# A change to a kernel

A Trainium2 kernel in raw Bass. Each change is traced through the code before it is run; then its result is given, and at the end why.

## The inputs

From the reference program:

~~~python
kernel_name = 'mk_vit_tower_cls_d1_tok_img256_r4_778c12'
~~~

The reference program's inputs, by name, type and shape:

~~~text
x: float32 [32, 1, 224, 224]
cls_tok: float32 [1, 1, 64]
L0_tok_W: float32 [64, 49]
L0_tok_b: float32 [64]
L0_tok_pos: float32 [1, 1024, 64]
L0_attn_dt: float32 [64, 16]
L0_attn_B_w: float32 [16, 64]
L0_attn_C_w: float32 [64, 16]
L0_attn_conv_w: float32 [64, 1, 4]
L0_attn_conv_b: float32 [64]
L0_attn_in_w: float32 [128, 64]
L0_attn_in_b: float32 [128]
L0_attn_out_w: float32 [64, 64]
L0_attn_out_b: float32 [64]
L0_attn_gamma: float32 [64]
L0_attn_beta: float32 [64]
L0_ffn_ln1_w: float32 [64]
L0_ffn_ln2_w: float32 [64]
L0_ffn_wq: float32 [64, 64]
L0_ffn_wk: float32 [32, 64]
L0_ffn_wv: float32 [32, 64]
L0_ffn_wo: float32 [64, 64]
L0_ffn_router_w: float32 [8, 64]
L0_ffn_w1: float32 [8, 170, 64]
L0_ffn_w2: float32 [8, 64, 170]
L0_ffn_w3: float32 [8, 170, 64]
~~~

## The kernel

This version passes the check below. Parts that the changes do not touch are left out, as marked.

~~~python
from contextlib import ExitStack
import concourse.bass as bass
from concourse import mybir
F32 = mybir.dt.float32
BF16 = mybir.dt.bfloat16
F16 = mybir.dt.float16
ALU = mybir.AluOpType
ACT = mybir.ActivationFunctionType
AX_X = mybir.AxisListType.X
P = 128
D = 64
IMG, PATCH = 224, 7
GRID = IMG // PATCH
PIX = PATCH * PATCH
L = GRID * GRID
T = L + 1
TP = T + 1
THIRD = TP // 3
STATE = 16
TAPS = 4
NH, NKV, HD = 4, 2, 16
# ... lines 22 to 30 left out
    kind, e = UNITS[i]
    return e if kind == "e" else NE + e
def unit_rows(i):
    kind, e = UNITS[i]
# ... lines 35 to 43 left out
C_IDENT = 0
C_MEAN = C_IDENT + P
# ... lines 46 to 58 left out
def shape_constants():
# ... lines 60 to 63 left out
    c[:, C_IDENT:C_IDENT + P] = eye
# ... lines 65 to 71 left out
    c[:, C_MASK_K:C_MASK_K + P] = np.where(later.T, MASKED, 0)
# ... lines 73 to 80 left out
    cos, sin = np.cos(freqs).T, np.sin(freqs).T
# ... lines 82 to 96 left out
EARLY, EARLY_END = columns(("vec", 32), ("tok_w", P), ("mean", P), ("pos", TP), ("in_r", P), ("in_p", P),
                           ("dt_w", P), ("b_w", P), ("c_w", P), ("out_w", P))
# ... lines 99 to 101 left out
def lay_out(a):
# ... lines 103 to 113 left out
    laid = {"patches": np.ascontiguousarray(x.reshape(images // 2, 2 * PIX, L))}
# ... lines 115 to 117 left out
    single = {"tok_b": a["L0_tok_b"], "in_b_p": a["L0_attn_in_b"][:D], "in_b_r": a["L0_attn_in_b"][D:],
              "conv_b": a["L0_attn_conv_b"], "out_b": a["L0_attn_out_b"], "gamma": a["L0_attn_gamma"],
              "beta": a["L0_attn_beta"], "ln1": a["L0_ffn_ln1_w"], "ln2": a["L0_ffn_ln2_w"]}
    single.update({f"tap{t}": a["L0_attn_conv_w"][:, 0, t] for t in range(TAPS)})
# ... lines 122 to 127 left out
    put(early, "tok_w", both(a["L0_tok_W"].T))
    put(early, "in_p", both(a["L0_attn_in_w"][:D].T))
    put(early, "in_r", both(a["L0_attn_in_w"][D:].T))
    put(early, "out_w", both(a["L0_attn_out_w"].T))
    for j in range(4):
        put(early, "dt_w", both(a["L0_attn_dt"]), 0, 2 * STATE * j)
        put(early, "b_w", both(a["L0_attn_B_w"].T), 0, 2 * STATE * j)
        put(early, "c_w", both(a["L0_attn_C_w"].T), 2 * STATE * j)
    for b in range(2):
        put(early, "pos", a["cls_tok"].reshape(D, 1), D * b)
        put(early, "pos", a["L0_tok_pos"][0].T, D * b, 1)
# ... lines 139 to 141 left out
    put(late, "qk_w", qk.T)
    put(late, "qk_swapped", qk[swap].T)
    put(late, "v_w", a["L0_ffn_wv"].T)
    for h in range(NH):
        put(late, "o_w", a["L0_ffn_wo"][:, HD * h:HD * (h + 1)].T, 32 * h)
    put(late, "router", both(a["L0_ffn_router_w"].T))
    w2 = a["L0_ffn_w2"]
    for q, places in enumerate(DOWN_LEFT):
        for b, (j, e) in enumerate(places):
            put(late, "w2", w2[2 * q + b, :, :FULL].T, 0, q * P + D * b)
            put(late, "w2", w2[e, :, FULL:].T, LEFT * j, (PAIRS + q) * P + D * b)
    for name in ("w1", "w3"):
        w, raw = a["L0_ffn_" + name], np.zeros((P, SLOTS * P), np.float32)
        for u in range(2):
            for e in range(NE):
                raw[D * u:D * (u + 1), e * P:(e + 1) * P] = w[e, :FULL].T
            for i, experts in enumerate(LEFTOVERS):
                for j, e in enumerate(experts):
                    at = (NE + i) * P + LEFT * j
                    raw[D * u:D * (u + 1), at:at + LEFT] = w[e, FULL:].T
# ... lines 162 to 165 left out
VEC = ["tok_b", "in_b_p", "in_b_r", "conv_b", "out_b", "gamma", "beta", "ln1", "ln2",
       "tap0", "tap1", "tap2", "tap3", "ln_eps", "rms_eps", "bn_a", "bn_b", "eps_product"]
class Chip:
    def __init__(self, nc, ctx, images):
# ... lines 170 to 180 left out
        self.out_w = self.part("early", "out_w")
# ... lines 182 to 206 left out
    def const(self, at, n=P):
        return self.consts[:, at:at + n]
    def v(self, name):
        i = VEC.index(name)
        return self.vec[:, i:i + 1]
QUAD = 4
XP_RING, H_RING, GATE_RING_M, CONV_RING, O_RING, PATCH_RING = 2, 3, 8, 7, 3, 4
FIRST_AT = {-2: range(1, 4), -1: range(4, 8), 0: range(8, 15), 1: range(15, 20), 2: range(20, 27)}
def mix_order(pairs):
    order = []
    for s in range(-2, pairs + QUAD + 1):
# ... lines 218 to 220 left out
        step = [("embed", s + 2), ("mean", s + 1), ("scale", s)]
        step += {0: [("decay", g)], 2: [("c", p + 2), ("out", p), ("out", p + 1), ("gated", p + 2), ("gated", p + 3),
                     ("take_out", p), ("take_out", p + 1)],
                 3: [("out", p + 2), ("out", p + 3), ("take_out", p + 2), ("take_out", p + 3)]}.get(back, [])
        step += [("res", s), ("xp", s), ("var", s + 1)]
        step += [("states", g)] if back == 1 else []
        step.append(("conv", s - 1))
# ... lines 228 to 230 left out
        order += [("first", n) for n in FIRST_AT.get(s, ())]
    return order
FIRST_PRODUCTS = (1, 4, 8, 10, 15, 17, 20, 22)
def mix_slots(pairs):
    products = []
    for kind, x in mix_order(pairs):
        if kind in ("embed", "mean", "res", "xp", "var", "decay", "out"):
            products.append((kind, x))
        elif kind == "scan":
            products.append(("b", x))
        elif kind == "c":
            products += [("c", x), ("c", x + 1)]
        elif kind == "first" and x in FIRST_PRODUCTS:
            products.append((kind, x))
    slot = {key: u % 4 for u, key in enumerate(products)}
    earlier = {key: products[u - 4] if u >= 4 else None for u, key in enumerate(products)}
    return slot, earlier
def mix(nc, chip, dram, images):
    pairs = images // 2
    h_dram, o_dram = dram["h"], dram["mixed"]
    order = mix_order(pairs)
    slot, earlier = mix_slots(pairs)
    with ExitStack() as ctx:
        def sem(name):
            return ctx.enter_context(nc.semaphore(name))
        def ring(name, n, cols=L):
            return [ctx.enter_context(nc.sbuf_tensor(f"{name}{k}", [P, cols], F32)) for k in range(n)]
        patches, h, xc, sq = ring("patches", PATCH_RING), ring("h", H_RING, TP), ring("xc", H_RING), ring("sq", 2)
        xp, gate, xconv = ring("xp", XP_RING, T + TAPS - 1), ring("gate", GATE_RING_M), ring("xconv", CONV_RING)
        o = ring("o", O_RING, TP)
        decay, scan, = ring("decay", 1)[0], ring("scan", 1)[0]
        states = ring("states", 1, T)[0]
        single = ring("single", 1, 16)[0]
        one, f_xc, f_sq, f_gate, f_xp, f_conv, f_decay, f_y, f_o, f_h = (single[:, i:i + 1] for i in range(10))
        ones = bass.AP(single, 0, [[16, P], [0, L]])
        early_loaded, late_loaded = sem("early_loaded"), sem("late_loaded")
        rest_loaded = sem("rest_loaded")
        patches_loaded = [sem(f"patches_loaded{k}") for k in range(PATCH_RING)]
        h_stored = [sem(f"h_stored{k}") for k in range(H_RING)]
# ... lines 270 to 276 stand in the diff
        N_PRESET = 1 + XP_RING + 2 * H_RING + O_RING
        def halves(ap):
            return ap.rearrange("p (c n) -> p c n", c=2)
        def product(key):
            return chip.psum[:, 2 * slot[key]:2 * slot[key] + 2, :]
        def one_column(n):
            return chip.bank[2 * slot["first", n]][:, 0:1]
        block = ctx.enter_context(nc.Block())
        @block.sync
        def _(sp):
            def load(p):
                sp.dma_start(patches[p % PATCH_RING][0:2 * PIX, :], dram["patches"][p])\
                  .then_inc(patches_loaded[p % PATCH_RING], 16)
            sp.dma_start(chip.early[:, 0:EARLY_FIRST], dram["early_weights"][:, 0:EARLY_FIRST]).then_inc(early_loaded, 16)
            load(0)
            sp.dma_start(chip.early[:, EARLY_FIRST:], dram["early_weights"][:, EARLY_FIRST:]).then_inc(rest_loaded, 16)
            for p in range(1, PATCH_RING):
                load(p)
            sp.dma_start(chip.late[:, :], dram["late_weights"]).then_inc(late_loaded, 16)
            sp.dma_start(chip.consts[:, :], dram["shape_consts"]).then_inc(late_loaded, 16)
            for kind, p in order:
                if kind == "embed":
                    sp.wait_ge(s["h_ready"], p + 1)
                    sp.dma_start(bass.AP(h_dram.tensor, p * (2 * D * TP), [[TP, P], [1, TP]]), h[p % H_RING][:, :])\
                      .then_inc(h_stored[p % H_RING], 16)
                    if p + PATCH_RING < pairs:
                        sp.wait_ge(s["embed_ready"], p + 1)
# ... lines 304 to 309 stand in the diff
                sp.wait_ge(h_stored[k], 16 * len(range(k, pairs, H_RING)))
            for k in range(O_RING):
                sp.wait_ge(o_stored[k], 16 * len(range(k, pairs, O_RING)))
            sp.wait_ge(late_loaded, 32)
        @block.gpsimd
        def _(pool):
            pool.memset(one, 1.0).then_inc(preset, 1)
            for k in range(XP_RING):
                pool.memset(xp[k][:, 0:TAPS - 1], 0.0).then_inc(preset, 1)
            for k in range(H_RING):
                pool.memset(h[k][:, T:TP], 0.0).then_inc(preset, 1)
            for k in range(O_RING):
                pool.memset(o[k][:, T:TP], 0.0).then_inc(preset, 1)
            pool.wait_ge(early_loaded, 16)
            for k in range(H_RING):
                pool.tensor_copy(h[k][:, 0:1], chip.pos[:, 0:1]).then_inc(preset, 1)
        @block.scalar
        def _(act):
            act.wait_ge(early_loaded, 16)
            for kind, x in order:
                if kind == "mean":
                    act.wait_ge(s["xc_ready"], x + 1)
                    if x >= 2:
                        act.wait_ge(s["u_ready"], x - 1)
                    act.activation(sq[x % 2][:, :], xc[x % H_RING][:, :], ACT.Square).then_inc(s["sq_ready"], 1)
                elif kind == "var":
                    act.wait_ge(s["var_ready"], x + 1)
                    act.activation(halves(sq[x % 2][:, :]), product(("var", x)), ACT.Ln, bias=chip.v("ln_eps"))\
                       .then_inc(s["log_ready"], 1)
                    act.wait_ge(s["log_ready"], x + 1)
                    act.activation(sq[x % 2][:, :], sq[x % 2][:, :], ACT.Exp, scale=-0.5).then_inc(s["rstd_ready"], 1)
                elif kind == "res":
                    act.wait_ge(s["res_ready"], x + 1)
                    if x >= GATE_RING_M:
                        act.wait_ge(s["out_ready"], x - GATE_RING_M + 1)
                    act.activation(halves(gate[x % GATE_RING_M][:, :]), product(("res", x)), ACT.Silu,
                                   bias=chip.v("in_b_r")).then_inc(s["gate_ready"], 1)
                elif kind == "xp":
                    act.wait_ge(s["xp_summed"], x + 1)
                    act.wait_ge(preset, N_PRESET)
                    if x >= XP_RING:
# ... lines 351 to 356 stand in the diff
                        act.wait_ge(s["carried_ready"], x)
                    act.activation(halves(decay[:, :]), product(("decay", x)), ACT.Exp).then_inc(s["decay_ready"], 1)
                elif kind == "first" and x in (3, 5, 6, 9, 11, 16):
                    act.wait_ge(first, x - 1)
                    if x == 3:
                        ins = act.activation(f_sq, f_xc, ACT.Square)
                    elif x == 5:
                        ins = act.activation(f_sq, one_column(4), ACT.Ln, bias=chip.v("ln_eps"))
                    elif x == 6:
                        ins = act.activation(f_sq, f_sq, ACT.Exp, scale=-0.5)
                    elif x == 9:
                        ins = act.activation(f_gate, one_column(8), ACT.Silu, bias=chip.v("in_b_r"))
                    elif x == 11:
                        ins = act.activation(f_xp, one_column(10), ACT.Identity, bias=chip.v("in_b_p"))
                    else:
                        ins = act.activation(f_decay, one_column(15), ACT.Exp)
                    ins.then_inc(first, 1)
        @block.vector
        def _(dve):
            dve.wait_ge(early_loaded, 16)
            dve.tensor_scalar(chip.pos[:, 1:T], chip.pos[:, 1:T], chip.v("tok_b"), None, ALU.add).then_inc(posed, 1)
            dve.wait_ge(posed, 1)
            dve.wait_ge(preset, N_PRESET)
            for kind, x in order:
                if kind == "embed":
                    to = h[x % H_RING][:, 1:T]
                    dve.wait_ge(s["embed_ready"], x + 1)
                    if x >= H_RING:
                        dve.wait_ge(h_stored[x % H_RING], 16 * (x // H_RING))
                    dve.tensor_tensor(halves(to), product(("embed", x)), halves(chip.pos[:, 1:T]), ALU.add)\
                       .then_inc(s["h_ready"], 1)
                elif kind == "mean":
                    dve.wait_ge(s["mean_ready"], x + 1)
                    if x >= H_RING:
                        dve.wait_ge(s["xp_summed"], x - H_RING + 1)
                    dve.tensor_tensor(halves(xc[x % H_RING][:, :]), halves(h[x % H_RING][:, 1:T]),
                                      product(("mean", x)), ALU.subtract).then_inc(s["xc_ready"], 1)
                elif kind == "scale":
                    dve.wait_ge(s["rstd_ready"], x + 1)
                    dve.tensor_tensor(xc[x % H_RING][:, :], xc[x % H_RING][:, :], sq[x % 2][:, :], ALU.mult)\
# ... lines 397 to 408 stand in the diff
                elif kind == "scan":
                    dve.wait_ge(s["decay_ready"], x + 1)
                    dve.wait_ge(first, 18)
                    dve.tensor_tensor_scan(scan[:, :], decay[:, :], ones, f_decay, ALU.mult, ALU.mult)\
                       .then_inc(s["scan_ready"], 1)
                    dve.wait_ge(s["b_ready"], x + 1)
                    dve.wait_ge(s["scan_ready"], x + 1)
                    dve.tensor_tensor(halves(scan[:, :]), halves(scan[:, :]), product(("b", x)), ALU.mult)\
                       .then_inc(s["bx_ready"], 1)
                    dve.wait_ge(s["bx_ready"], x + 1)
                    dve.tensor_tensor_scan(states[:, 1:], ones, scan[:, :], states[:, 0:1], ALU.mult, ALU.add)\
                       .then_inc(s["states_ready"], 1)
                elif kind == "states":
                    dve.wait_ge(s["states_ready"], x + 1)
                    dve.tensor_tensor(scan[:, :], states[:, 0:L], decay[:, :], ALU.mult).then_inc(s["carried_ready"], 1)
                    dve.wait_ge(s["carried_ready"], x + 1)
                    dve.tensor_tensor(states[:, 1:], states[:, 1:], scan[:, :], ALU.subtract).then_inc(s["y_ready"], 1)
                elif kind == "gated":
                    dve.wait_ge(s["c_ready"], x + 1)
                    dve.wait_ge(s["gate_ready"], x + 1)
                    g = gate[x % GATE_RING_M][:, :]
# ... lines 430 to 443 stand in the diff
                        ins = dve.bn_stats(chip.stats[:, at:at + 6], to[:, c * THIRD:min((c + 1) * THIRD, T)])
                    ins.then_inc(s["stats_ready"], 1)
                elif kind == "first" and x in (2, 7, 12, 13, 14, 18, 19, 21, 23, 24, 25, 26):
                    dve.wait_ge(first, x - 1)
                    if x == 2:
                        ins = dve.tensor_tensor(f_xc, chip.pos[:, 0:1], one_column(1), ALU.subtract)
                    elif x == 7:
                        ins = dve.tensor_tensor(f_xc, f_xc, f_sq, ALU.mult)
                    elif x == 12:
                        ins = dve.tensor_scalar(f_conv, f_xp, chip.v("tap3"), chip.v("conv_b"), ALU.mult, ALU.add)
                    elif x in (13, 14):
                        ins = dve.tensor_copy(xp[x - 13][:, TAPS - 1:TAPS], f_xp)
                    elif x == 18:
                        ins = dve.tensor_tensor(states[:, 0:1], one_column(17), f_decay, ALU.mult)
                    elif x == 19:
                        ins = dve.tensor_copy(f_y, one_column(17))
                    elif x == 21:
                        ins = dve.tensor_tensor(f_gate, f_gate, one_column(20), ALU.mult)
                    elif x == 23:
                        ins = dve.scalar_tensor_tensor(f_o, one_column(22), chip.v("out_b"), f_conv, ALU.add, ALU.add)
                    else:
                        ins = dve.tensor_copy(o[x - 24][:, 0:1], f_o)
                    ins.then_inc(first, 1)
        @block.tensor
        def _(pe):
            read_by = {"embed": "h_ready", "mean": "xc_ready", "var": "log_ready", "res": "gate_ready",
                       "xp": "xp_ready", "decay": "decay_ready", "b": "bx_ready", "c": "g_ready", "out": "o_ready"}
            first_read = {1: 2, 4: 5, 8: 9, 10: 11, 15: 16, 17: 19, 20: 21, 22: 23}
            def slot_free(key):
                if earlier[key] is not None:
                    kind, x = earlier[key]
                    if kind == "first":
                        pe.wait_ge(first, first_read[x])
                    else:
                        pe.wait_ge(s[read_by[kind]], x + 1)
            def whole(key, w, x):
                to = product(key)
                for c in range(2):
                    ins = pe.matmul(to[:, c, :], w, x[:, c * 512:(c + 1) * 512], start=True, stop=True)
                return ins
            def by_columns(key, w, g):
                to = product(key)
                for c in range(2):
                    for j in range(QUAD):
                        rows = slice(32 * j, 32 * (j + 1))
                        x = xconv[(QUAD * g + j) % CONV_RING]
# ... lines 490 to 493 left out
            for kind, x in order:
                if kind == "embed":
                    pe.wait_ge(patches_loaded[x % PATCH_RING], 16 * (x // PATCH_RING + 1))
                    slot_free((kind, x))
                    whole((kind, x), chip.tok_w[0:2 * PIX], patches[x % PATCH_RING][0:2 * PIX, :])\
                        .then_inc(s["embed_ready"], 1)
                elif kind == "mean":
                    pe.wait_ge(s["h_ready"], x + 1)
                    slot_free((kind, x))
                    whole((kind, x), chip.mean, h[x % H_RING][:, 1:T]).then_inc(s["mean_ready"], 1)
                elif kind == "var":
                    pe.wait_ge(s["sq_ready"], x + 1)
                    slot_free((kind, x))
                    whole((kind, x), chip.mean, sq[x % 2][:, :]).then_inc(s["var_ready"], 1)
                elif kind == "res":
                    pe.wait_ge(s["u_ready"], x + 1)
                    pe.wait_ge(rest_loaded, 16)
                    slot_free((kind, x))
                    whole((kind, x), chip.in_r, xc[x % H_RING][:, :]).then_inc(s["res_ready"], 1)
                elif kind == "xp":
                    pe.wait_ge(s["u_ready"], x + 1)
                    slot_free((kind, x))
                    whole((kind, x), chip.in_p, xc[x % H_RING][:, :]).then_inc(s["xp_summed"], 1)
                elif kind == "decay":
                    pe.wait_ge(s["xconv_ready"], QUAD * (x + 1))
                    slot_free((kind, x))
                    by_columns((kind, x), chip.dt_w, x).then_inc(s["dt_ready"], 1)
                elif kind == "scan":
                    pe.wait_ge(s["xconv_ready"], QUAD * (x + 1))
                    slot_free(("b", x))
                    by_columns(("b", x), chip.b_w, x).then_inc(s["b_ready"], 1)
                elif kind == "c":
                    pe.wait_ge(s["y_ready"], x // QUAD + 1)
                    slot_free(("c", x))
                    slot_free(("c", x + 1))
                    for c in range(2):
                        for p in (x, x + 1):
                            rows = slice(32 * (p % QUAD), 32 * (p % QUAD + 1))
                            ins = pe.matmul(product(("c", p))[:, c, :], chip.c_w[rows],
                                            states[rows, 1 + c * 512:1 + (c + 1) * 512], start=True, stop=True)
                            if c == 1:
                                ins.then_inc(s["c_ready"], 1)
# ... lines 536 to 542 stand in the diff
                              20: (chip.c_w[0:2 * STATE], f_y[0:2 * STATE]), 22: (chip.out_w, f_gate)}[x]
                    pe.wait_ge(first, x - 1)
                    if x >= 8:
                        pe.wait_ge(rest_loaded, 16)
                    slot_free((kind, x))
                    pe.matmul(one_column(x), w, got, start=True, stop=True).then_inc(first, 1)
def normalize(nc, chip, dram, images):
    turns = images // 4
    with ExitStack() as ctx:
        counts = []
        def sem(name):
            counts.append(ctx.enter_context(nc.semaphore(name)))
            return counts[-1]
        def two(name):
            return [ctx.enter_context(nc.sbuf_tensor(f"{name}{k}", [P, TP], F32)) for k in range(2)]
        def small(name, cols):
            return ctx.enter_context(nc.sbuf_tensor(name, [P, cols], F32))
        mixed, h_in, h, xc, sq, rstd, both_norms, z, hn = (
            two("n_" + x) for x in ("mixed", "h_in", "h", "xc", "sq", "rstd", "both_norms", "z", "hn"))
        own, both, spread, var = small("own", 2), small("both", 1), small("spread", 1), small("var", 1)
        rows_of = [small(f"rows_of_w{k}", SLOTS * P) for k in (1, 3)]
        ones = small("ones_row", P)
        largest, smallest, scale, peak, diag = (small(x, n) for x, n in (
            ("largest", 2), ("smallest", 2), ("scale", 2), ("peak", 1), ("diag", 2)))
        loaded = [sem("n_loaded0"), sem("n_loaded1")]
        stored = [sem("n_stored0"), sem("n_stored1")]
        tail_stored = sem("tail_stored")
        batch = sem("batch")
        batch_summed = sem("batch_summed")
        batch_power = sem("batch_power")
        rows_loaded, cleared, prepared, peaks = sem("rows_loaded"), sem("n_cleared"), sem("prepared"), sem("peaks")
        names = """scaled_ready h_ready mean_ready xc_ready sq_ready var_ready log_ready rstd_ready
            log2_ready norms_ready z_ready hn_ready""".split()
        s = {name: sem("n_" + name) for name in names}
        bank = chip.bank
        start_counts(nc, counts)
        block = ctx.enter_context(nc.Block())
        def rows(name, image):
            return bass.AP(dram[name].tensor, image * (D * TP), [[TP, P], [1, TP]])
        @block.sync
        def _(sp):
# ... lines 584 to 586 left out
            def store(i):
                for ready, tile, to in (("h_ready", h, "h2"), ("z_ready", z, "z"), ("hn_ready", hn, "hn")):
                    for k in range(2):
                        sp.wait_ge(s[ready], START + 2 * i + k + 1)
                        sp.dma_start(rows(to, 4 * i + 2 * k), tile[k][:, :]).then_inc(stored[k], 16)
                        if to == "h2":
                            sp.dma_start(bass.AP(dram[to].tensor, images * D * TP + 2 * i + k, [[TP, P], [1, 1]]),
                                         tile[k][:, L:T], allow_slow_non_contiguous=True).then_inc(stored[k], 16)
# ... lines 595 to 616 left out
        def _(pe):
            pe.wait_ge(batch, START + 1)
            pe.matmul(bank[6][:, 0:2], chip.const(C_HALF), own[:, :], start=True, stop=True).then_inc(batch_summed, 1)
            pe.wait_ge(batch, START + 4)
            pe.matmul(bank[6][:, 0:1], chip.const(C_HALF), spread[:, :], start=True, stop=True)\
              .then_inc(batch_summed, 1)
            def average(k, x):
                for c in range(3):
                    ins = pe.matmul(bank[3 * k + c][:, 0:THIRD], chip.const(C_MEAN),
                                    x[:, c * THIRD:(c + 1) * THIRD], start=True, stop=True)
                return ins
            for i in range(turns):
# ... lines 629 to 636 left out
                if i == 2:
                    pe.wait_ge(prepared, START + 13)
                    pe.transpose(bank[7][0:2, 0:P], largest[:, :], chip.const(C_IDENT)).then_inc(peaks, 1)
# ... lines 640 to 643 left out
        def _(act):
# ... lines 645 to 649 left out
            act.activation(var[:, :], var[:, :], ACT.Exp, scale=-0.5).then_inc(batch_power, 1)
            act.wait_ge(batch, START + 8)
            for i in range(turns):
                n = [2 * i + k + 1 for k in range(2)]
                for k in range(2):
                    act.wait_ge(loaded[k], START + (i + 1) * 32)
                    act.wait_ge(s["h_ready"], START + 2 * i)
                    act.activation(mixed[k][:, :], mixed[k][:, :], ACT.Identity, scale=chip.v("bn_a"),
                                   bias=chip.v("bn_b")).then_inc(s["scaled_ready"], 1)
# ... lines 659 to 661 left out
                for k in range(2):
                    act.wait_ge(s["var_ready"], START + n[k])
                    act.activation(thirds(rstd[k][:, :]), chip.thirds(3 * k), ACT.Ln,
                                   bias=chip.v("ln_eps")).then_inc(s["log_ready"], 1)
                for k in range(2):
                    act.activation(thirds(both_norms[k][:, :]), chip.thirds(3 * k), ACT.Ln, scale=1.0 + RMS_EPS,
                                   bias=chip.v("eps_product")).then_inc(s["log2_ready"], 1)
                for k in range(2):
                    act.wait_ge(s["log_ready"], START + n[k])
                    act.activation(rstd[k][:, :], rstd[k][:, :], ACT.Exp, scale=-0.5).then_inc(s["rstd_ready"], 1)
                for k in range(2):
                    act.wait_ge(s["log2_ready"], START + n[k])
                    act.activation(both_norms[k][:, :], both_norms[k][:, :], ACT.Exp, scale=-0.5)\
                       .then_inc(s["norms_ready"], 1)
        @block.vector
        def _(dve):
            def prepare(i):
                if i == 0:
                    for w, by in ((chip.qk_w, "ln1"), (chip.qk_swapped, "ln1"), (chip.v_w, "ln1"), (chip.router, "ln2")):
                        dve.tensor_scalar(w, w, chip.v(by), None, ALU.mult).then_inc(prepared, 1)
                    for to, at in ((chip.ident16, C_IDENT), (chip.mask_q16, C_MASK_Q), (chip.mask_k16, C_MASK_K)):
                        dve.tensor_copy(to[:, :], chip.const(at)).then_inc(prepared, 1)
                    dve.tensor_copy(chip.spread16[:, :], chip.const(C_SPREAD, 2 * PAIRS * P)).then_inc(prepared, 1)
                elif i in (1, 2):
# ... lines 686 to 689 left out
                    dve.tensor_scalar(w[:, :], w[:, :], chip.v("ln2"), None, ALU.mult).then_inc(prepared, 1)
# ... lines 691 to 693 left out
                    if k == 1:
                        dve.wait_ge(prepared, START + 12)
                        dve.scalar_tensor_tensor(largest[:, :], smallest[:, :], -1.0, largest[:, :], ALU.mult, ALU.max)\
# ... lines 697 to 700 left out
                        dve.tensor_scalar(diag[0:2, :], chip.const(C_IDENT)[0:2, 0:2], peak[0:2, :], None, ALU.mult)\
                           .then_inc(prepared, 1)
                elif i == 3:
# ... lines 704 to 706 left out
                    dve.reciprocal(scale[:, :], largest[:, :]).then_inc(prepared, 1)
                    dve.tensor_scalar(chip.unscale[:, :], largest[:, :], 1.0 / (W_TOP * X_SCALE), None, ALU.mult)\
                       .then_inc(prepared, 1)
                    dve.wait_ge(prepared, START + 17)
                    dve.tensor_scalar(scale[:, :], scale[:, :], W_TOP, None, ALU.mult).then_inc(prepared, 1)
                elif i in (4, 5):
                    k = i - 4
                    to, half, by = (chip.w1, chip.w3)[k], SLOTS * P, scale[:, k:k + 1]
                    dve.wait_ge(prepared, START + 19)
                    dve.tensor_scalar(to[:, 0:half], rows_of[k][:, :], by, None, ALU.mult).then_inc(prepared, 1)
                    dve.wait_ge(prepared, START + 20 + 2 * k)
                    dve.scalar_tensor_tensor(to[:, half:], rows_of[k][:, :], by, to[:, 0:half], ALU.mult, ALU.subtract)\
# ... lines 719 to 725 left out
            dve.scalar_tensor_tensor(spread[:, :], spread[:, :], spread[:, 0:1], own[:, 1:2], ALU.mult, ALU.add)\
               .then_inc(batch, 1)
            dve.wait_ge(batch_summed, START + 2)
            dve.tensor_scalar(var[:, :], bank[6][:, 0:1], BN_EPS, None, ALU.add).then_inc(batch, 1)
            dve.wait_ge(batch_power, START + 2)
            dve.tensor_tensor(chip.v("bn_a"), var[:, :], chip.v("gamma"), ALU.mult).then_inc(batch, 1)
            dve.wait_ge(batch, START + 6)
            dve.tensor_tensor(both[:, :], both[:, :], chip.v("bn_a"), ALU.mult).then_inc(batch, 1)
            dve.wait_ge(batch, START + 7)
            dve.tensor_tensor(chip.v("bn_b"), chip.v("beta"), both[:, :], ALU.subtract).then_inc(batch, 1)
            for i in range(turns):
                n = [2 * i + k + 1 for k in range(2)]
                for k in range(2):
                    dve.wait_ge(s["scaled_ready"], START + n[k])
                    dve.wait_ge(stored[k], START + 64 * i)
                    dve.tensor_tensor(h[k][:, :], h_in[k][:, :], mixed[k][:, :], ALU.add).then_inc(s["h_ready"], 1)
# ... lines 742 to 746 left out
                for k in range(2):
                    dve.wait_ge(s["rstd_ready"], START + n[k])
                    dve.tensor_tensor(z[k][:, :], xc[k][:, :], rstd[k][:, :], ALU.mult).then_inc(s["z_ready"], 1)
                for k in range(2):
                    dve.wait_ge(s["norms_ready"], START + n[k])
                    dve.tensor_tensor(hn[k][:, :], xc[k][:, :], both_norms[k][:, :], ALU.mult)\
# ... lines 753 to 764 left out
        for part, first, n in ((0, 0, min(keys, 512)), (1, 512, keys - 512)):
# ... lines 766 to 778 left out
    tile, _, heads, first, n, _ = MAX_ITEMS[q]
# ... lines 780 to 783 left out
    groups, first = [], 0
# ... lines 785 to 798 left out
    def earlier(kind, m, n, x=0):
# ... lines 800 to 908 left out
def attend(nc, chip, dram, images):
# ... lines 910 to 915 left out
    with ExitStack() as ctx:
# ... lines 917 to 943 left out
        MAX_BANKS, SCORE_BANKS, SUM_BANK, SHARED_BANK = (0, 1), (2, 4), 6, 7
# ... lines 945 to 966 left out
        def _(sp):
# ... lines 968 to 992 left out
            def place_shift(m):
# ... lines 994 to 999 left out
                sp.dma_start(split[m % 3][rows, 0:NH, 0:L], bass.AP(tensor, at, [[M_COLS * P, 3], [L, NH], [1, L]]))\
                  .then_inc(shift_placed[m % 3], 16)
                sp.dma_start(split[m % 3][rows, 0:NH, L:TP],
                             bass.AP(tensor, at + NH * L + 30, [[M_COLS * P, 3], [32, NH], [1, 2]]))\
                  .then_inc(shift_placed[m % 3], 16)
            def store_x2(m):
# ... lines 1006 to 1008 left out
                sp.dma_start(bass.AP(dram["x2"].tensor, (images + m % 2) * D * TP + m // 2, [[TP, D], [1, 1]]),
                             x2[0:D, L:T], allow_slow_non_contiguous=True).then_inc(x2_stored, 16)
# ... lines 1011 to 1024 left out
        def _(pool):
# ... lines 1026 to 1053 left out
            for kind, m, x in plan["pool"]:
# ... lines 1055 to 1058 left out
                elif x == 0:
                    pool.wait_ge(shared_read, START + use_of["turn", m, 5])
                    pool.tensor_tensor(qk[0:QK, :], by_cos[0:QK, :], by_sin[0:QK, :], ALU.add).then_inc(split_steps, 1)
                elif x == 1:
                    pool.wait_ge(parts_stored, START + 16 * m)
                    pool.tensor_tensor(p3[:, HI, :], by_cos[0:QK, :], by_sin[0:QK, :], ALU.add).then_inc(split_steps, 1)
# ... lines 1065 to 1073 left out
        def _(act):
            act.wait_ge(cleared, START + N_CLEARED)
            def exponentials(m, x):
# ... lines 1077 to 1083 left out
                act.activation(pr[(2 * at + half) % RING][0:keys, :, 0:n], psum[0:keys, b:b + 2, 0:n], ACT.Exp,
                               scale=HD ** -0.5).then_inc(exps, 1)
            def take_v(m):
# ... lines 1087 to 1089 left out
                got = shared[:, 0:9 * NKV * HD].rearrange("p (t g c) -> p t g c", t=9, g=NKV)
                act.activation(v[m % 2][:, 0:8, :, 0:HD].rearrange("p t g c -> p (t g) c"),
                               got[:, 0:8].rearrange("p t g c -> p (t g) c"), ACT.Copy)
                act.activation(v[m % 2][0:1, 8, :, 0:HD], got[0:1, 8], ACT.Copy).then_inc(shared_read, 1)
# ... lines 1094 to 1114 left out
        def _(dve):
# ... lines 1116 to 1120 left out
            dve.tensor_copy(causal[:, 512 - P:512], chip.const(C_MASK_Q)).then_inc(cleared, 1)
            dve.wait_ge(cleared, START + N_CLEARED)
            def take_turn(m, c):
# ... lines 1124 to 1129 left out
                dve.tensor_tensor(to[0:QK, cols], shared[0:QK, 0:THIRD], chip.const(table, TP)[0:QK, cols], ALU.mult)\
                   .then_inc(shared_read, 1)
            def take_max(m, q):
                tile, h, heads, _, n, part = MAX_ITEMS[q]
                at = m * N_MAX + q
                got = bank[MAX_BANKS[at % 2]]
# ... lines 1136 to 1139 left out
                if diagonal_alone(q):
                    dve.tensor_tensor_reduce(allowed[at % 2][:, 0:n], got[:, 0:n], causal[:, 512 - n:512], 1.0, -3e38,
                                             ALU.add, ALU.max, mx[:, part, col:col + 1]).then_inc(max_taken, 1)
                elif tile < TILES:
                    dve.tensor_reduce(mx[:, part, col:col + (heads - 1) * TILES + 1:TILES],
                                      got[:, 0:heads * n].rearrange("p (h n) -> p h n", h=heads), AX_X, ALU.max)\
                       .then_inc(max_taken, 1)
                else:
                    dve.tensor_reduce(mx[:, part, M_COLS - 1:M_COLS], got[:, 0:n], AX_X, ALU.max).then_inc(max_taken, 1)
# ... lines 1149 to 1153 left out
            def normalize_chunk(m, c):
# ... lines 1155 to 1162 left out
                dve.tensor_tensor(cells, cells, ratio.unsqueeze(2).to_broadcast([P, w // 32, 32]), ALU.mult)\
# ... lines 1164 to 1168 left out
            def add_residual(m, c):
# ... lines 1170 to 1174 left out
                dve.tensor_tensor(x2[0:D, lo:hi], z[m % 2][0:D, lo:hi], shared[0:D, 0:hi - lo], ALU.add)\
# ... lines 1176 to 1281 left out
BLOCK = 512
# ... lines 1283 to 1286 left out
GATE_RING = 4
AHEAD_STEPS = 6
N_TILES = L // P
# ... lines 1290 to 1331 left out
def route_and_mix_experts(nc, chip, dram, images):
# ... lines 1333 to 1338 left out
    with ExitStack() as ctx:
# ... lines 1340 to 1347 left out
        base = [sb(f"base{k}", L) for k in range(2)]
        flat = sb("flat", L)
        high, low = sb("high", L, F16), sb("low", L, F16)
        halves = [[sb(f"halves{k}{b}", L, F16) for b in range(2)] for k in range(2)]
        turned = [sb(f"turned{k}", L, BF16) for k in range(2)]
        squares, rms = sb("squares", L), sb("rms", L)
        gate = [sb(f"gate{r}", BLOCK) for r in range(GATE_RING)]
# ... lines 1355 to 1358 left out
        whole = sb("whole", L)
# ... lines 1360 to 1399 left out
        def _(sp):
# ... lines 1401 to 1403 left out
            def emit(n, c):
                sp.wait_ge(closes, START + n * 2 + c + 1)
                sp.dma_start(bass.AP(dram["out"].tensor, n * (2 * D * T) + c * BLOCK, [[T, P], [1, BLOCK]]),
                             cut(whole, c)).then_inc(stored[c], 16)
            def move(slot):
                for b in range(2):
                    for part, source in enumerate((high, low)):
                        sp.dma_start(halves[slot][b][D * part:D * (part + 1), :], source[D * b:D * (b + 1), :])\
# ... lines 1412 to 1425 left out
            sp.dma_start(bass.AP(dram["out"].tensor, L, [[T, P], [2 * D * T, TAIL], [1, 1]]),
                         whole[:, 0:TAIL], allow_slow_non_contiguous=True).then_inc(tail_stored, 16)
# ... lines 1428 to 1433 left out
        def _(pool):
            pool.memset(wparts[:, :], 0.0).then_inc(cleared, 1)
            pool.wait_ge(loaded[0], START + 32)
            pool.tensor_tensor(base[0][:, :], x2[0][:, 0:L], h2[0][:, 0:L], ALU.add).then_inc(based, 1)
            for i in range(turns):
                for k in range(2):
                    n = 2 * i + k
                    for f in range(BLOCKS):
                        pool.wait_ge(folds, START + n * 2 + (f // 2 - 1))
                        for p in range(1, PAIRS):
# ... lines 1444 to 1446 left out
                            pool.tensor_tensor(added[f][:, :], (weighed[0] if p == 1 else added[f])[:, :],
                                               weighed[p][:, :], ALU.add).then_inc(adds, 1)
                        if f == 0:
# ... lines 1450 to 1452 left out
                            pool.tensor_tensor(base[s][:, :], x2[s][:, 0:L], h2[s][:, 0:L], ALU.add)\
                                .then_inc(based, 1)
        @block.scalar
        def _(act):
            act.wait_ge(cleared, START + 1)
            def prepare(kind, n, slot, times, at):
                if kind == "square":
                    act.wait_ge(loaded[slot], START + times * 32)
                    act.activation(squares[:, :], x2[slot][:, 0:L], ACT.Square).then_inc(squared, 1)
                elif kind == "norm":
                    act.wait_ge(shared_read, START + at)
                    act.activation(rms[:, :], rms[:, :], ACT.Ln, bias=chip.v("rms_eps")).then_inc(rms_ready, 1)
                    act.wait_ge(rms_ready, START + n * 2 + 1)
                    act.activation(rms[:, :], rms[:, :], ACT.Exp, scale=-0.5).then_inc(rms_ready, 1)
# ... lines 1467 to 1473 left out
            def take_gate(n, y):
# ... lines 1475 to 1477 left out
                act.activation(gate[y % GATE_RING][0:held, :], bank[A_BANKS[y % 2]][0:held, :], ACT.Silu,
                               scale=chip.unscale[0:held, 0:1]).then_inc(gates, 1)
# ... lines 1480 to 1506 left out
            act.activation(gate[0][:, 0:N_UNITS * TW], bank[A_BANKS[0]][:, 0:N_UNITS * TW], ACT.Silu,
                           scale=chip.unscale[:, 0:1]).then_inc(tail_gate, 1)
# ... lines 1509 to 1511 left out
        def _(dve):
            dve.wait_ge(cleared, START + 1)
            first_weight = groups(chip.const(C_FIRST, GR * NE))
# ... lines 1515 to 1518 left out
            def choose(pair, x, at):
# ... lines 1520 to 1533 left out
                if x == 1:
                    dve.wait_ge(exp_ready, START + pair + 1)
                    then(dve.tensor_reduce(per_group[:, :], pb, AX_X, ALU.add))
                    then(dve.reciprocal(per_group[:, :], per_group[:, :]), 2)
                elif x == 2:
                    then(dve.tensor_tensor(pb, pb, to_all(per_group), ALU.mult))
                    then(dve.tensor_reduce(best[:, :], pb, AX_X, ALU.max), 2)
                elif x == 3:
                    then(dve.tensor_tensor(oh, pb, to_all(best), ALU.is_equal))
                    then(dve.tensor_tensor(oh, oh, first_weight, ALU.mult), 2)
# ... lines 1544 to 1546 left out
                elif x == 5:
                    then(dve.scalar_tensor_tensor(second[:, :], one_hot[:, :], -2.0, prob[:, :], ALU.mult, ALU.add))
                    then(dve.tensor_reduce(best2[:, :], sc, AX_X, ALU.max), 2)
                elif x == 6:
                    then(dve.tensor_tensor(ot, sc, to_all(best2), ALU.is_equal))
                    then(dve.tensor_tensor(ot, ot, first_weight, ALU.mult), 2)
# ... lines 1553 to 1555 left out
                elif x == 8:
                    then(dve.tensor_tensor(oh, oh, ot, ALU.add))
                    then(dve.tensor_tensor(pb, pb, oh, ALU.mult), 2)
                elif x == 9:
                    then(dve.scalar_tensor_tensor(per_group[:, :], best[:, :], 1e-9, best2[:, :], ALU.add, ALU.add))
                    then(dve.reciprocal(per_group[:, :], per_group[:, :]), 2)
                elif x == 10:
                    then(dve.tensor_tensor(pb, pb, to_all(per_group), ALU.mult))
# ... lines 1564 to 1570 left out
            def prepare(kind, x, pair, slot, at):
# ... lines 1572 to 1576 left out
                elif kind == "flat":
                    dve.wait_ge(rms_ready, START + pair * 2 + 2)
                    dve.tensor_tensor(flat[:, :], x2[slot][:, 0:L], rms[:, :], ALU.mult).then_inc(flat_ready, 1)
                elif x == 0:
                    dve.wait_ge(moved, START + pair * 64)
                    dve.scalar_tensor_tensor(high[:, :], x2[slot][:, 0:L], X_SCALE, rms[:, :], ALU.mult, ALU.mult)\
                       .then_inc(flat_ready, 1)
                else:
                    dve.wait_ge(flat_ready, START + pair * 3 + 2)
                    dve.scalar_tensor_tensor(low[:, :], flat[:, :], X_SCALE, high[:, :], ALU.mult, ALU.subtract)\
                       .then_inc(flat_ready, 1)
            def hide(n, y):
# ... lines 1589 to 1593 left out
                dve.scalar_tensor_tensor(hidden[i][0:held, :], bank[B_BANKS[y % 2]][0:held, :],
                                         chip.unscale[0:held, 1:2], gate[y % GATE_RING][0:held, :],
                                         ALU.mult, ALU.mult).then_inc(hiddens, 1)
            def weigh(n, g, at):
# ... lines 1598 to 1601 left out
                dve.tensor_tensor(weighed[p][:, :], bank[OUT_BANKS[g % 2]], spread[g % 2][:, :], ALU.mult)\
# ... lines 1603 to 1612 left out
            for i in range(turns):
                for k in range(2):
                    n = 2 * i + k
                    for kind, x in E_ORDER:
# ... lines 1617 to 1620 left out
                        elif kind == "close":
# ... lines 1622 to 1624 left out
                            dve.tensor_tensor(cut(whole, x), cut(base[k], x), total[:, :], ALU.add)\
# ... lines 1626 to 1632 left out
            dve.scalar_tensor_tensor(hidden[0][:, 0:N_UNITS * TW], bank[B_BANKS[0]][:, 0:N_UNITS * TW],
                                     chip.unscale[:, 1:2], gate[0][:, 0:N_UNITS * TW], ALU.mult, ALU.mult)\
# ... lines 1635 to 1637 left out
            dve.tensor_tensor(weighed[0][:, 0:PAIRS * TW], bank[OUT_BANKS[0]][:, 0:PAIRS * TW],
                              spread[0][:, 0:PAIRS * TW], ALU.mult).then_inc(tail_weighed, 1)
            dve.wait_ge(tail_weighed, START + 1)
            dve.tensor_reduce(added[0][:, 0:TW], weighed[0][:, 0:PAIRS * TW].rearrange("p (g n) -> p n g", g=PAIRS),
                              AX_X, ALU.add).then_inc(tail_weighed, 1)
# ... lines 1643 to 1645 left out
            dve.tensor_tensor(whole[:, 0:TAIL], base[pairs % 2][:, 0:TAIL], total[:, 0:TAIL], ALU.add)\
               .then_inc(tail_closed, 1)
        @block.tensor
        def _(pe):
# ... lines 1650 to 1675 left out
            def up(kind, n, y, slot):
# ... lines 1677 to 1687 left out
                for part in range(2):
                    at = (part * SLOTS + unit_slot(i)) * P
                    ins = pe.matmul(to[0:held, :], weights[:, at:at + held], cut(halves[slot][b], c),
# ... lines 1691 to 1743 left out
            for i in range(turns):
                for k in range(2):
                    n = 2 * i + k
                    for kind, x in E_ORDER:
# ... lines 1748 to 1753 left out
                        elif kind == "fold":
                            pe.wait_ge(adds, START + n * (ADDS * BLOCKS) + ADDS * 2 * (x + 1))
                            pe.wait_ge(closes, START + n * 2 + x)
                            for b in range(2):
                                ins = pe.matmul(total[D * b:D * (b + 1), :], chip.const(C_FOLD, D),
# ... lines 1759 to 1765 left out
            for banks, weights in ((A_BANKS, chip.w1), (B_BANKS, chip.w3)):
                for i in range(N_UNITS):
                    held = unit_rows(i)
                    for b in range(2):
                        first = i * TW + b * TAIL
                        for part in range(2):
                            at = (part * SLOTS + unit_slot(i)) * P
                            ins = pe.matmul(bank[banks[0]][0:held, first:first + TAIL], weights[:, at:at + held],
                                            halves[pairs % 2][b][:, 0:TAIL], start=part == 0, stop=part == 1)
# ... lines 1775 to 1802 left out
            for b in range(2):
                ins = pe.matmul(total[D * b:D * (b + 1), 0:TAIL], chip.const(C_FOLD, D),
# ... lines 1805 to 1811 left out
        chip = Chip(nc, ctx, images)
# ... lines 1813 to 1816 left out
def kernel(**inputs):
# ... lines 1818 to 1825 left out
    dram["out"] = nc.dram_tensor("out", (images // 2, 2, D, T), F32, kind="ExternalOutput").ap()
    build(nc, dram)
    result = run_bass_kernel_spmd(nc, [arrays], core_ids=[0])
    return np.asarray(result.results[0]["out"]).transpose(0, 1, 3, 2).reshape(images, T, D)
~~~

## The check

Each version is built for the chip and then run in the instruction-level simulator with its race detector on. The run must end, and the outputs must be finite and agree with the reference within bounds. A version can fail by a data race, a semaphore race, a deadlock, NaN or inf, wrong values, a read of memory that it has not written, or a refusal by the build. The simulator fills memory that was never written with NaN and refuses most reads of bytes that still belong to an earlier tile.

## Change 1, to the kernel above

~~~diff
--- before.py
+++ after.py
@@ -270,7 +270,7 @@
         o_stored = [sem(f"o_stored{k}") for k in range(O_RING)]
         preset, posed, first = sem("preset"), sem("posed"), sem("first")
         names = """embed_ready h_ready mean_ready xc_ready sq_ready var_ready log_ready rstd_ready u_ready
-            res_ready gate_ready xp_summed xp_ready conv_steps xconv_ready dt_ready decay_ready b_ready
+            res_ready gate_ready xp_summed xp_ready first_tap conv_steps xconv_ready dt_ready decay_ready b_ready
             scan_ready bx_ready states_ready carried_ready y_ready c_ready g_ready out_ready o_ready
             stats_ready""".split()
         s = {name: sem(name) for name in names}
@@ -304,6 +304,7 @@
                         load(p + PATCH_RING)
                 elif kind == "take_out":
                     sp.wait_ge(s["o_ready"], p + 1)
+                    sp.wait_ge(first, 26)
                     sp.dma_start(bass.AP(o_dram.tensor, p * (2 * D * TP), [[TP, P], [1, TP]]), o[p % O_RING][:, :])\
                       .then_inc(o_stored[p % O_RING], 16)
             for k in range(H_RING):
@@ -351,6 +352,20 @@
                         act.wait_ge(s["xconv_ready"], x - XP_RING + 1)
                     act.activation(halves(xp[x % XP_RING][:, TAPS:]), product(("xp", x)), ACT.Identity,
                                    bias=chip.v("in_b_p")).then_inc(s["xp_ready"], 1)
+                    act.wait_ge(s["xp_ready"], x + 1)
+                    act.wait_ge(first, 14)
+                    if x >= CONV_RING:
+                        act.wait_ge(s["out_ready"], x - CONV_RING + 1)
+                    act.activation(xconv[x % CONV_RING][:, :], xp[x % XP_RING][:, 1:1 + L], ACT.Identity,
+                                   bias=chip.v("conv_b"), scale=chip.v("tap0")).then_inc(s["first_tap"], 1)
+                elif kind == "take_out":
+                    to = o[x % O_RING]
+                    act.wait_ge(s["out_ready"], x + 1)
+                    if x >= O_RING:
+                        act.wait_ge(s["stats_ready"], x - O_RING + 1)
+                        act.wait_ge(o_stored[x % O_RING], 16 * (x // O_RING))
+                    act.activation(halves(to[:, 1:T]), product(("out", x)), ACT.Identity, bias=chip.v("out_b"))\
+                       .then_inc(s["o_ready"], 1)
                 elif kind == "decay":
                     act.wait_ge(s["dt_ready"], x + 1)
                     if x >= 1:
@@ -397,12 +412,10 @@
                        .then_inc(s["u_ready"], 1)
                 elif kind == "conv":
                     to, got = xconv[x % CONV_RING], xp[x % XP_RING]
-                    dve.wait_ge(s["xp_ready"], x + 1)
-                    dve.wait_ge(first, 14)
-                    dve.tensor_scalar(to[:, :], got[:, 1:1 + L], chip.v("tap0"), chip.v("conv_b"), ALU.mult, ALU.add)\
-                       .then_inc(s["conv_steps"], 1)
+                    dve.wait_ge(s["first_tap"], x + 1)
                     for t in range(1, TAPS):
-                        dve.wait_ge(s["conv_steps"], x * (TAPS - 1) + t)
+                        if t > 1:
+                            dve.wait_ge(s["conv_steps"], x * (TAPS - 2) + t - 1)
                         dve.scalar_tensor_tensor(to[:, :], got[:, t + 1:t + 1 + L], chip.v(f"tap{t}"), to[:, :],
                                                  ALU.mult, ALU.add)\
                            .then_inc(s["conv_steps" if t < TAPS - 1 else "xconv_ready"], 1)
@@ -430,14 +443,7 @@
                     dve.tensor_tensor(halves(g), product(("c", x)), halves(g), ALU.mult).then_inc(s["g_ready"], 1)
                 elif kind == "take_out":
                     to = o[x % O_RING]
-                    dve.wait_ge(s["out_ready"], x + 1)
-                    dve.wait_ge(s["xconv_ready"], x + 1)
                     dve.wait_ge(first, 26)
-                    if x >= O_RING:
-                        dve.wait_ge(o_stored[x % O_RING], 16 * (x // O_RING))
-                    dve.scalar_tensor_tensor(halves(to[:, 1:T]), product(("out", x)), chip.v("out_b"),
-                                             halves(xconv[x % CONV_RING][:, :]), ALU.add, ALU.add)\
-                       .then_inc(s["o_ready"], 1)
                     dve.wait_ge(s["o_ready"], x + 1)
                     for c in range(3):
                         at = x * 18 + 6 * c
@@ -536,7 +542,13 @@
                 elif kind == "out":
                     pe.wait_ge(s["g_ready"], x + 1)
                     slot_free((kind, x))
-                    whole((kind, x), chip.out_w, gate[x % GATE_RING_M][:, :]).then_inc(s["out_ready"], 1)
+                    pe.wait_ge(late_loaded, 32)
+                    to = product((kind, x))
+                    for w, got, n in ((chip.const(C_IDENT), xconv[x % CONV_RING], 0),
+                                      (chip.out_w, gate[x % GATE_RING_M], 1)):
+                        for c in range(2):
+                            ins = pe.matmul(to[:, c, :], w, got[:, c * 512:(c + 1) * 512], start=n == 0, stop=n == 1)
+                    ins.then_inc(s["out_ready"], 1)
                 elif kind == "first" and x in FIRST_PRODUCTS:
                     w, got = {1: (chip.mean, chip.pos[:, 0:1]), 4: (chip.mean, f_sq), 8: (chip.in_r, f_xc),
                               10: (chip.in_p, f_xc), 15: (chip.dt_w, f_conv), 17: (chip.b_w, f_conv),
~~~

### Trace

**1. The diff, hunk by hunk.**
- Names: one new semaphore, `first_tap`.
- SP `take_out`: adds `wait_ge(first, 26)` before the store of `o`.
- ACT `xp`: adds a self-wait on `xp_ready`, a wait `first` ≥ 14, a wait on `out_ready` for x ≥ 7, and an Identity activation that writes `xconv[x % 7]` from `xp[x % 2][:, 1:1+L]`.
- ACT `take_out`: new branch. It writes `o[x % 3][:, 1:T]` from the `out` product with bias `out_b` and increments `o_ready`.
- DVE `conv`: tap 0, its `xp_ready` wait and its `first` ≥ 14 wait are removed. It waits on `first_tap`, and `conv_steps` goes from three per pair to two.
- DVE `take_out`: the sum and its `out_ready`, `xconv_ready` and `o_stored` waits are removed. `first` ≥ 26 and `o_ready` remain.
- PE `out`: an identity matmul of `xconv` opens each bank's group and the `out_w` matmul closes it; `late_loaded` ≥ 32 is added.

**2. The order of the items.** SP, ACT, DVE and PE all walk the same `order`. In `mix_order`, a trip s builds `step` from `("embed", s + 2)`, `("mean", s + 1)`, `("scale", s)`, then `("res", s), ("xp", s), ("var", s + 1)`, then `("conv", s - 1)`. The last line of the trip is `order += [("first", n) for n in FIRST_AT.get(s, ())]`. Lines 218 to 220 and 228 to 230 are left out; whatever they hold, the `first` items are appended in a separate statement of the same trip.
- s = -2: embed 0, then first 1, 2, 3.
- s = -1: embed 1, mean 0, var 0, then first 4 to 7.
- s = 0: embed 2, mean 1, scale 0, res 0, xp 0, var 1, then first 8 to 14.
- s = 1: xp 1, conv 0, then first 15 to 19.
- s = 2: xp 2, conv 1, then first 20 to 26.

**3. What `first` counts.** Every `first` item ends in `then_inc(first, 1)`, and item x waits for `first` ≥ x-1. Item 1 waits for 0. So the value runs 1, 2, 3 and on, and 14 is reached only when item 14 has finished. Ownership: PE holds 1, 4, 8, 10, 15, 17, 20, 22; ACT holds `(3, 5, 6, 9, 11, 16)`; DVE holds 2, 7, 12, 13, 14, 18, 19, 21, 23 to 26. Together they are 1 to 26, each once.

**4. Is the value 14 available where the old wait stood?** The old wait was on DVE at conv 0, in trip s = 1. DVE's own items 12, 13 and 14 stand at the end of trip 0, before it. ACT reached items 9 and 11 at the end of its trip 0 without waiting on conv. That chain closed.

**5. Is it available where the new wait stands?** The new wait is on ACT in the `xp` branch. For x = 0 that is trip s = 0, before the trip's `first` items. ACT's program there reads: res 0 (Silu into gate), xp 0 (Identity into `xp[0]`), `act.wait_ge(s["xp_ready"], 1)`, `act.wait_ge(first, 14)`, the first tap, var 1, then items 9 and 11.
ACT's items before this point are 3, 5 and 6. DVE supplies 7 and PE supplies 8. PE's item 8 needs `first` ≥ 7, `rest_loaded` and its slot. Even when all of that is met, `first` stops at 8.
Item 9 is `act.activation(f_gate, one_column(8), ACT.Silu, ...)`, on ACT itself, behind the wait for 14. Item 10 on PE waits for `first` ≥ 9. Item 11 is also on ACT. Items 12 to 14 on DVE need at least 11.
So ACT waits for 14, while 14 needs items 9 and 11 from later in ACT's own stream.

**6. Could some other line break this circle?** Could another engine raise `first`? The printed increments are one per item in the three `ins.then_inc(first, 1)` forms and the PE matmul. SP and Pool have none printed. Could ACT run item 9 ahead? The ACT stream waits in program order, and its queue is strict FIFO. Could xp 0 be dropped? x = 0 is a valid pair for any nonempty input, and a kernel with no xp 0 would have no output. Could `FIRST_AT` be moved? The diff leaves it alone.

**7. How far do the others get?** PE can issue var 1 only after `sq_ready` ≥ 2, which ACT gives at mean 1, before xp 0; its slot may pass. PE reaches item 8, then stops at item 10. DVE stops at item 12, for `first` ≥ 11. SP goes on to wait for `h_ready`. Nothing frees ACT.

**8. Does anything fail sooner?** Before ACT's xp 0 the changed code executes nothing: the PE `out`, `take_out` and `conv` hunks come later in the order. The ACT self-wait on `xp_ready` ≥ 1 follows its own increment and is met. No changed read or write precedes the block, so no new race or unwritten read can come first.

**9. The remaining places, briefly.**
- `conv_steps`: taps 1 and 2 increment it, two per pair. At pair x, t = 2 waits for 2x+1 and t = 3 for 2x+2, which matches.
- `xconv` reuse: tap 0 for x ≥ 7 waits for `out_ready` ≥ x-6, so `out` x-7 has read the slot; the slot's `b` and decay readers precede `out` through the `g_ready` chain.
- PE `out`: the start matmul and stop matmul of each column half go to one bank, and two halves are two banks, so no group clears another's bits. The increment on the last matmul is sound, since matmuls complete in program order.
- The result is identity × `xconv` plus `out_w` product plus `out_b`, the same sum as before; `C_IDENT` comes from `shape_consts`, covered by `late_loaded` ≥ 32.
- `o` columns: ACT writes 1:T, DVE items 24 to 26 write column 0, and SP now waits for `first` ≥ 26.
- ACT operands: scale and bias are `[P, 1]` columns and the source and destination are fp32 in SBUF or PSUM, all legal by the Trainium skill's page "ScalarE activation tables: per-element evaluation and per-set limits".

**10. Weighing.** The data flow of the moved tap and of the PE sum looks consistent. The carried-over wait `act.wait_ge(first, 14)` is the fault: on ACT it stands before ACT's own items 9 and 11, in the same trip. This does not depend on timing and is met at the first pair. The forecast is that the kernel stops with ACT at `first` ≥ 14 while the count is at most 8.

Verdict before the run: it deadlocks (chance of passing: 2 in 100).

### Result

The version deadlocked.

~~~text
DeadlockException: Deadlock detected!
simulate(): machine quiescent with 16 timeline(s) still parked — deadlock:
  Core 0: ACT waits for DVE, DVE waits for ACT.
  Core 0: ACT is stuck at I-210 (Activati
~~~

## Trying a fix

Step 5 found it: ACT parks at `act.wait_ge(first, 14)` inside xp 0, ahead of its items 9 and 11. The message, cut after I-210, names the ACT and DVE circle. The tap needs that wait, so its place must move: ACT's `conv` items follow trip 0's `first` items.

~~~diff
--- before.py
+++ after.py
@@ -353,4 +353,5 @@
                     act.activation(halves(xp[x % XP_RING][:, TAPS:]), product(("xp", x)), ACT.Identity,
                                    bias=chip.v("in_b_p")).then_inc(s["xp_ready"], 1)
+                elif kind == "conv":
                     act.wait_ge(s["xp_ready"], x + 1)
                     act.wait_ge(first, 14)
~~~

At conv 0, in trip 1, ACT has already issued items 9 and 11, so DVE can bring `first` to 14. For x >= 7 the tap still waits for `out` x-7, which likely stands at or before the preceding trip; left-out lines settle the group positions. `xp` reuse remains covered, because `xconv_ready` follows `first_tap`. The main risk is a second fault in the unexecuted `take_out` and `out` code, whose printed counts agree. Chance of passing: 88 in 100.

The patched version passed the check.

The run confirms that the moved tap clears the circle and that the `take_out`, `out` and `conv_steps` hunks pass beside it; no hunk was tested alone, and the patched version was not run on a chip. The patch cures the fault. ACT keeps tap 0, which now stands behind the next trip's `var` work instead of directly behind `xp`. The place given for `out` x-7 leaned on left-out lines.

## Why change 1 failed

The deciding rule comes from the code: an in-order stream must not wait for a count that needs its own later increments. Before the change the same wait stood on DVE at conv 0, behind DVE's own items 12 to 14, and ACT reached items 9 and 11 without it.

The waits are real semaphore waits in ACT's stream, and the Trainium skill's page "Debugging Trainium Hangs" lists unsatisfiable semaphore waits as a cause, so a chip would hang too (not run).

The trace in hindsight. Step 5 decided it, and steps 2 and 4 hold with it. Step 3's ownership recounts as 8 on PE, 6 on ACT and 12 on DVE, 26 in all. The stop at 8 in steps 5 and 7 also holds: item 8's slot was last used by mean 1, which DVE reads before the block.

One count in step 6 is false: the printed increments of `first` are two `ins.then_inc(first, 1)` lines, on ACT and on DVE, and the PE matmul's, three in all, not three and the matmul. Its conclusion, one increment per item, is unaffected.

The pass of the patched version agrees, for the simulator only, with step 9's claims about `conv_steps`, `xconv` reuse, the identity matmul and the `o` columns.

To carry over. When a step moves to another engine together with its wait on a shared counter, list which increments the awaited value needs, and check that none of them comes, directly or through another engine, from work that stands after the wait in the new engine's stream.
